# A change to a kernel

A Trainium2 kernel in Tile. Each change is traced through the code before it is run; then its result is given, and at the end why.

## The inputs

From the reference program:

~~~python
kernel_name = 'mk_adj_resnorm_d2_adj_512_c99611'
def setup_inputs(seed: int = 0):
    np.random.seed(seed)
    _w = jnp.asarray
    def _rec_inputs():
        import jax
        import jax.numpy as jnp
        _gk = jax.random.key(seed)
        x = -0.0002928 + 1 * jax.random.normal(jax.random.fold_in(_gk, 1), (128, 128, 512), jnp.float32)
        _a = jax.random.bernoulli(jax.random.fold_in(_gk, 2), 0.125, (128, 128, 128))
        adj = _a
        return x, adj
    x, adj = _rec_inputs()
    def _L0_gnn_setup():
        import jax, jax.numpy as jnp
        import numpy as np
        QUERY_DIM = 512
        HEADS = 4
        DIM_HEAD = 64
        INNER = HEADS * DIM_HEAD
        B, N = (4, 2048)
        key = jax.random.key(seed)
        ks = jax.random.split(key, 6)
        s = 1.0 / np.sqrt(QUERY_DIM)
        x = jax.random.normal(ks[0], (B, N, QUERY_DIM), dtype=jnp.float32)
        adjacency_mask = jax.random.randint(ks[1], (B, N, N), 0, 2) > 0
        Wq = jax.random.normal(ks[2], (QUERY_DIM, INNER), dtype=jnp.float32) * s
        Wk = jax.random.normal(ks[3], (QUERY_DIM, INNER), dtype=jnp.float32) * s
        Wv = jax.random.normal(ks[4], (QUERY_DIM, INNER), dtype=jnp.float32) * s
        Wo = jax.random.normal(ks[5], (INNER, QUERY_DIM), dtype=jnp.float32) * (1.0 / np.sqrt(INNER))
        bo = jnp.zeros((QUERY_DIM,), dtype=jnp.float32)
        return {'x': x, 'adjacency_mask': adjacency_mask, 'Wq': Wq, 'Wk': Wk, 'Wv': Wv, 'Wo': Wo, 'bo': bo}
    _L0_gnn_all = _L0_gnn_setup()
    _L0_gnn_in = {k: v for k, v in _L0_gnn_all.items() if k in ('Wq', 'Wk', 'Wv', 'Wo', 'bo', )}
    del _L0_gnn_all
    def _L1_gnn_setup():
        import jax, jax.numpy as jnp
        import numpy as np
        EMB = 512
        HEADS = 8
        HEAD_DIM = 64
        INNER = HEADS * HEAD_DIM
        B, S = (2, 2048)
        SCALE = HEAD_DIM ** (-0.5)
        MIN_SCORE = -1000000000.0
        LN_EPS = 1e-05
        key = jax.random.key(seed)
        ks = jax.random.split(key, 6)
        x = jax.random.normal(ks[0], (B, S, EMB), dtype=jnp.float32)
        graph_mask = jax.random.uniform(ks[1], (B, S, S)) < 0.05
        gamma = jnp.ones((EMB,), jnp.float32)
        beta = jnp.zeros((EMB,), jnp.float32)
        w_qkv = jax.random.normal(ks[2], (3 * INNER, EMB), jnp.float32) * EMB ** (-0.5)
        w_out = jax.random.normal(ks[3], (EMB, INNER), jnp.float32) * INNER ** (-0.5)
        b_out = jnp.zeros((EMB,), jnp.float32)
        return {'x': x, 'graph_mask': graph_mask, 'gamma': gamma, 'beta': beta, 'w_qkv': w_qkv, 'w_out': w_out, 'b_out': b_out}
    _L1_gnn_all = _L1_gnn_setup()
    _L1_gnn_in = {k: v for k, v in _L1_gnn_all.items() if k in ('gamma', 'beta', 'w_qkv', 'w_out', 'b_out', )}
    del _L1_gnn_all
    return {
        "x": x,
        "adj": adj,
        "L0_gnn_Wq": _L0_gnn_in["Wq"],
        "L0_gnn_Wk": _L0_gnn_in["Wk"],
        "L0_gnn_Wv": _L0_gnn_in["Wv"],
        "L0_gnn_Wo": _L0_gnn_in["Wo"],
        "L0_gnn_bo": _L0_gnn_in["bo"],
        "L1_gnn_gamma": _L1_gnn_in["gamma"],
        "L1_gnn_beta": _L1_gnn_in["beta"],
        "L1_gnn_w_qkv": _L1_gnn_in["w_qkv"],
        "L1_gnn_w_out": _L1_gnn_in["w_out"],
        "L1_gnn_b_out": _L1_gnn_in["b_out"],
    }
~~~

## The kernel

This version passes the check below.

~~~python
from contextlib import ExitStack
import numpy as np
import concourse.bass as bass
import concourse.tile as tile
from concourse import mybir
from concourse._compat import with_exitstack
from concourse.masks import make_identity
F32 = mybir.dt.float32
U8 = mybir.dt.uint8
AF = mybir.ActivationFunctionType
ALU = mybir.AluOpType
AX = mybir.AxisListType
PSUM = bass.MemoryType.PSUM
P = 128
D = 64
G = 2
EPS = 1e-5
NEG0 = -float(np.finfo(np.float32).max)
NEG1 = -1e9
SCALE = D ** -0.5
@with_exitstack
def kernel_body(ctx: ExitStack, tc: tile.TileContext, x, adj, wq, wk, wv, wo, bo,
                            gamma, beta, w_qkv, w_out, b_out, out):
    nc = tc.nc
    B, N, E = x.shape
    KC = E // P
    NG = B // G
    T = G * N
    INNER = (wq.shape[1], w_out.shape[1])
    HEADS = (INNER[0] // D, INNER[1] // D)
    const = ctx.enter_context(tc.tile_pool(name="const", bufs=1))
    one = ctx.enter_context(tc.tile_pool(name="one", bufs=1))
    two = ctx.enter_context(tc.tile_pool(name="two", bufs=2))
    three = ctx.enter_context(tc.tile_pool(name="three", bufs=3))
    four = ctx.enter_context(tc.tile_pool(name="four", bufs=4))
    dram = ctx.enter_context(tc.tile_pool(name="dram", bufs=2, space=bass.MemoryType.DRAM))
    ps_mm = ctx.enter_context(tc.tile_pool(name="ps_mm", bufs=6, space=PSUM))
    ps_st = ctx.enter_context(tc.tile_pool(name="ps_st", bufs=1, space=PSUM))
    ctx.enter_context(tc.manual_schedule())
    def mm_tile(name):
        return ps_mm.tile([P, 512], F32, tag="mm", name=name)
    later = []
    def flush(n=0):
        while len(later) > n:
            later.pop(0)()
    X, M = {}, {}
    def load(g):
        if g >= NG:
            return
        X[g] = four.tile([P, G, E], F32, tag="x", name=f"x_{g}")
        M[g] = four.tile([P, G, N], U8, tag="m", bufs=6, name=f"m_{g}")
        nc.sync.dma_start(X[g], x[g * G:(g + 1) * G].rearrange("b n e -> n b e"))
        nc.sync.dma_start(M[g], adj[g * G:(g + 1) * G].rearrange("b i j -> i b j"))
    load(0)
    ident = const.tile([P, P], F32, name="ident")
    make_identity(nc, ident)
    eye = const.tile([P, P], U8, name="eye")
    nc.vector.tensor_copy(eye, ident)
    mhalf = const.tile([P, 2], F32, name="mhalf")
    nc.gpsimd.memset(mhalf, -0.5)
    w0 = const.tile([P, KC, 3 * INNER[0]], F32, name="w0")
    for i, w in enumerate((wq, wk, wv)):
        nc.sync.dma_start(w0[:, :, i * INNER[0]:(i + 1) * INNER[0]],
                          w.rearrange("(c p) f -> p c f", p=P))
    nc.scalar.activation(w0[:, :, :INNER[0]], w0[:, :, :INNER[0]], AF.Copy, scale=SCALE)
    load(1)
    wo0 = const.tile([P, INNER[0] // P, E], F32, name="wo0")
    nc.sync.dma_start(wo0, wo.rearrange("(c p) f -> p c f", p=P))
    bias0 = const.tile([P, E], F32, name="bias0")
    nc.sync.dma_start(bias0, bo[None, :].to_broadcast([P, E]))
    bias1 = const.tile([P, E], F32, name="bias1")
    nc.sync.dma_start(bias1, b_out[None, :].to_broadcast([P, E]))
    w1 = const.tile([P, KC, 3 * INNER[1]], F32, name="w1")
    wo1 = const.tile([P, INNER[1] // P, E], F32, name="wo1")
    gb_raw = const.tile([2 * KC, P], F32, name="gb_raw")
    gb = const.tile([P, 2 * KC], F32, name="gb")
    setup = []
    def load_transposed(dst, src, name, scaled=0):
        rows, cols = src.shape
        raws = []
        for r in range(rows // P):
            if name == "w_qkv" and r < 8:
                raw = three.tile([P, cols], F32, tag="h", bufs=8, name=f"{name}_{r}")
            else:
                if r % 4 == 0:
                    four_rows = two.tile([P, 4, cols], F32, tag="qk1", name=f"{name}_{r}")
                raw = four_rows[:, r % 4]
            nc.sync.dma_start(raw, src[r * P:(r + 1) * P, :])
            raws.append(raw)
        def part(r):
            raw = raws[r]
            pt = mm_tile(f"{name}t_{r}")
            for c in range(cols // P):
                nc.tensor.transpose(pt[:, c * P:(c + 1) * P], raw[:, c * P:(c + 1) * P], ident)
            to = dst[:, :, r * P:(r + 1) * P]
            pt = pt.rearrange("p (c f) -> p c f", f=P)
            if r * P < scaled:
                nc.scalar.activation(to, pt, AF.Copy, scale=SCALE)
            elif r % 2:
                nc.scalar.copy(to, pt)
            else:
                nc.vector.tensor_copy(to, pt)
        setup.extend(lambda r=r: part(r) for r in range(rows // P))
    nc.sync.dma_start(gb_raw[:KC], gamma.rearrange("(c p) -> c p", p=P))
    nc.sync.dma_start(gb_raw[KC:], beta.rearrange("(c p) -> c p", p=P))
    def turn_gamma_beta():
        pt = mm_tile("gb_t")
        nc.tensor.transpose(pt[:, :2 * KC], gb_raw, ident[:2 * KC, :2 * KC])
        nc.vector.tensor_copy(gb, pt[:, :2 * KC])
    I1 = INNER[1]
    KH = KC // 2
    w1qk = w1[:, :, :2 * I1].rearrange("p c (t h f) -> p c t h f", t=2, h=2)
    w1v = w1[:, :, 2 * I1:].rearrange("p c (h f) -> p c h f", h=2)
    wsqk = const.tile([P, 3, KH, 2, I1 // 2], F32, name="wsqk")
    wsv = const.tile([P, 3, KH, I1 // 2], F32, name="wsv")
    def weight_sums():
        for w, ws in ((w1qk, wsqk), (w1v, wsv)):
            for c in range(KH):
                if w is w1qk:
                    b11, b12 = w[:, c, :, 0], w[:, c, :, 1]
                    b21, b22 = w[:, KH + c, :, 0], w[:, KH + c, :, 1]
                else:
                    b11, b12 = w[:, c, 0], w[:, c, 1]
                    b21, b22 = w[:, KH + c, 0], w[:, KH + c, 1]
                t2, t3, t4 = ws[:, 0, c], ws[:, 1, c], ws[:, 2, c]
                nc.vector.tensor_sub(t3, b22, b12)
                nc.vector.tensor_sub(b12, b12, b11)
                nc.vector.tensor_sub(t2, b22, b12)
                nc.vector.tensor_sub(t4, b21, t2)
    load_transposed(w1, w_qkv, "w_qkv", scaled=INNER[1])
    setup.append(turn_gamma_beta)
    load_transposed(wo1, w_out, "w_out")
    setup.append(weight_sums)
    W = (w0, w1)
    WO = (wo0, wo1)
    RATIO, H, XT, QK, V = {}, {}, {}, {}, {}
    def put(t, name):
        scr = dram.tile(list(t.shape), F32, tag=name.split("_")[0], name=name)
        nc.sync.dma_start(scr, t)
        return scr
    def fetch(dst, scr):
        src = scr.rearrange("(a r) q x -> r q a x", r=32)
        for q in range(4):
            nc.sync.dma_start(dst[32 * q:32 * q + 32], src[:, q])
    TURNED, SCR, RAW = {}, {}, {}
    def turn(l, g, b):
        if not 0 <= g < NG:
            return
        if b == 0:
            TURNED[l] = one.tile([P, 4, G * KC * 32], F32, tag=f"turned{l}", name=f"turned{l}_{g}")
        src = (X[g][:, b] if l == 0 else H[g, b]).rearrange("p (c a i) -> p a c i", a=4, i=32)
        if l == 0:
            dst = TURNED[l].rearrange("p a (i b c) -> p a b c i", b=G, c=KC)[:, :, b]
        else:
            dst = TURNED[l].rearrange("p a (b c i) -> p a b c i", b=G, c=KC)[:, :, b]
        nc.vector.transpose(dst, src)
        if b == G - 1:
            SCR[l] = put(TURNED[l], f"scr{l}_{g}")
    def arrive(l, g):
        if not 0 <= g < NG:
            return
        if l == 0:
            xT = XT[0, g] = two.tile([P, N, G, KC], F32, tag="xT0", name=f"xT0_{g}")
            fetch(xT.rearrange("p (a j) b c -> p a (j b c)", a=4), SCR[0])
        else:
            RAW[g] = one.tile([P, 4, G, KC, 32], F32, tag="raw", name=f"raw_{g}")
            fetch(RAW[g].rearrange("p a b c i -> p a (b c i)"), SCR[1])
    def first_transposed():
        xT = XT[0, 0] = two.tile([P, N, G, KC], F32, tag="xT0", name="xT0_0")
        for b in range(G):
            pt = mm_tile(f"xt_{b}")
            for c in range(KC):
                nc.tensor.transpose(pt[:, c * N:(c + 1) * N], X[0][:, b, c * P:(c + 1) * P], ident)
            (nc.scalar.copy, nc.vector.tensor_copy)[b](xT[:, :, b].rearrange("p n c -> p c n"),
                                                       pt.rearrange("p (c n) -> p c n", c=KC))
    def finish(g):
        if not 0 <= g < NG:
            return
        raw = RAW[g]
        xT = XT[1, g] = one.tile([P, KC, T], F32, tag="xT1", name=f"xT1_{g}")
        for c in range(KC):
            nc.scalar.activation(xT[:, c, :].rearrange("p (b a j) -> p b a j", b=G, a=4),
                                 raw[:, :, :, c, :].rearrange("p a b j -> p b a j"),
                                 AF.Identity, bias=gb[:, KC + c:KC + c + 1], scale=gb[:, c:c + 1])
        xs = one.tile([P, 4, KH, N], F32, tag="xs", name=f"xs_{g}")
        a = xT.rearrange("p (h c) (b n) -> p b h c n", h=2, b=2)
        s1, s2, s3, s4 = (xs[:, i] for i in range(4))
        for o, a0, a1, op in ((s1, a[:, 1, 0], a[:, 1, 1], ALU.add),
                              (s2, s1, a[:, 0, 0], ALU.subtract),
                              (s3, a[:, 0, 0], a[:, 1, 0], ALU.subtract),
                              (s4, a[:, 0, 1], s2, ALU.subtract)):
            nc.gpsimd.tensor_tensor(o, a0, a1, op=op)
        XS[g] = xs
    XS, ACC, EV = {}, {}, {}
    INTO = {1: ("a", True), 2: ("c", True), 6: ("a", False), 5: ("f", True), 7: ("a", False),
            4: ("a", False), 3: ("f", False)}
    def product(kind, g, i):
        if not 0 <= g < NG:
            return
        xT = XT[1, g].rearrange("p (h c) (b n) -> p b h c n", h=2, b=2)
        xs = XS[g]
        left = {1: xT[:, 0, 0], 2: xT[:, 0, 1], 3: xs[:, 3], 4: xT[:, 1, 1], 5: xs[:, 0],
                6: xs[:, 1], 7: xs[:, 2]}[i]
        w, ws = (w1qk, wsqk) if kind == "qk" else (w1v, wsv)
        def right(c):
            return {1: lambda: w[:, c, :, 0] if kind == "qk" else w[:, c, 0],
                    2: lambda: w[:, KH + c, :, 0] if kind == "qk" else w[:, KH + c, 0],
                    3: lambda: w[:, KH + c, :, 1] if kind == "qk" else w[:, KH + c, 1],
                    4: lambda: ws[:, 2, c], 5: lambda: w[:, c, :, 1] if kind == "qk" else w[:, c, 1],
                    6: lambda: ws[:, 0, c], 7: lambda: ws[:, 1, c]}[i]()
        which, first = INTO[i]
        if first and which == "c":
            ACC[kind, which] = mm_tile(f"{kind}{which}_{g}")
        elif first:
            ACC[kind, which] = ps_st.tile([P, 512], F32, tag=which, name=f"{kind}{which}_{g}")
        acc = ACC[kind, which]
        if kind == "qk":
            todo = [(acc[:, (t * 2 + j) * P:(t * 2 + j + 1) * P], right(c)[:, t, j * P:(j + 1) * P],
                     left[:, c], c) for t in range(2) for j in range(2) for c in range(KH)]
        else:
            todo = [(acc[:, :I1 // 2], left[:, c], right(c), c) for c in range(KH)]
        for n, (o, lhsT, rhs, c) in enumerate(todo):
            nc.tensor.matmul(o, lhsT, rhs, start=first and n == 0, stop=n == len(todo) - 1,
                             skip_group_check=True)
        taken(kind, g, i, acc)
    def taken(kind, g, i, acc):
        if i == 1:
            if kind == "qk":
                QK[1, g] = two.tile([P, 2 * I1 // P, T], F32, tag="qk1", name=f"qk1_{g}")
            else:
                V[1, g] = two.tile([P, G, I1], F32, tag="v1", name=f"v1_{g}")
        n = 512 if kind == "qk" else I1 // 2
        src = acc[:, :n]
        def whole(b, h):
            if kind == "qk":
                return QK[1, g].rearrange("p (t h j) n -> p t h j n", t=2, h=2)[:, :, h, :, b * N:(b + 1) * N]
            return V[1, g][:, b, h * n:(h + 1) * n]
        def like(ap, b, h):
            return ap.rearrange("p (t j n) -> p t j n", t=2, j=2) if kind == "qk" else ap
        if i in (1, 6, 7):
            e = one.tile([P, 512], F32, tag=f"e{i}", name=f"e{kind}{i}_{g}")[:, :n]
            EV[kind, i] = e
            nc.scalar.copy(e, src)
        elif i == 4:
            nc.scalar.copy(whole(1, 0), like(src, 1, 0))
        if i in (2, 3):
            b, h, e = (0, 0, EV[kind, 1]) if i == 2 else (0, 1, EV[kind, 6])
            nc.vector.tensor_add(whole(b, h), like(src, b, h), like(e, b, h))
        elif i == 7:
            f = ACC[kind, "f"][:, :n]
            nc.vector.tensor_add(whole(1, 1), like(f, 1, 1), like(EV[kind, 7], 1, 1))
    def chunk(l, g, n):
        if not 0 <= g < NG:
            return
        xT = XT[l, g]
        I = INNER[l]
        nq = I // P
        if n == 0:
            QK[l, g] = two.tile([P, 2 * nq, T], F32, tag=f"qk{l}", name=f"qk{l}_{g}")
            V[l, g] = two.tile([P, G, I], F32, tag=f"v{l}", name=f"v{l}_{g}")
        pm = mm_tile(f"p{l}_{g}_{n}")
        if n < nq:
            for f in (2 * n, 2 * n + 1):
                for c in range(KC):
                    o = pm[:, (f % 2) * T:(f % 2 + 1) * T]
                    nc.tensor.matmul(o.rearrange("p (b n) -> p b n", b=G),
                                     W[l][:, c, f * P:(f + 1) * P],
                                     xT[:, :, :, c].rearrange("p n b -> p b n"),
                                     start=(c == 0), stop=(c == KC - 1))
            dst = QK[l, g][:, 2 * n:2 * n + 2, :]
            src = pm.rearrange("p (f t) -> p f t", t=T)
        else:
            b = n - nq
            for c in range(KC):
                nc.tensor.matmul(pm[:, :I], xT[:, :, b, c], W[l][:, c, 2 * I:3 * I],
                                 start=(c == 0), stop=(c == KC - 1))
            dst, src = V[l, g][:, b, :], pm[:, :I]
        if (n + l) % 2:
            nc.scalar.copy(dst, src)
        else:
            nc.vector.tensor_copy(dst, src)
    SM, SUM, PT, AT, XB = {}, {}, {}, {}, {}
    def members(k):
        s, b = divmod(k, G)
        return [(l, g, b) for l, g in ((0, s - 1), (1, s - 3)) if 0 <= g < NG]
    def scores(k):
        both = members(k)
        made = []
        for l, g, b in both:
            H_ = HEADS[l]
            qk = QK[l, g]
            ps = [mm_tile(f"sc{l}_{g}_{b}_{s}").rearrange("p (k n) -> p k n", n=N) for s in range(2)]
            t = slice(b * N, (b + 1) * N)
            for h in range(H_):
                r = slice((h % 2) * D, (h % 2 + 1) * D)
                nc.tensor.matmul(ps[h % 2][:, h // 2, :], qk[r, h // 2, t],
                                 qk[r, H_ // 2 + h // 2, t], start=True, stop=True)
            made.append(ps)
        for (l, g, b), ps in zip(both, made):
            K = HEADS[l] // 2
            mask = M[g][:, b, :]
            if l == 1:
                m1 = two.tile([P, N], U8, tag="m1", name=f"m1_{g}_{b}")
                nc.vector.tensor_tensor(m1, mask, eye, op=ALU.max)
                mask = m1
            sm = two.tile([P, 2, K, N], F32, tag=f"sm{l}", bufs=1, name=f"sm{l}_{g}_{b}")
            nc.gpsimd.memset(sm, (NEG0, NEG1)[l])
            for s in range(2):
                nc.vector.copy_predicated(sm[:, s], mask[:, None, :].to_broadcast([P, K, N]),
                                          ps[s][:, :K, :])
            nmax = three.tile([P, 2, K], F32, tag=f"nmax{l}", name=f"nmax{l}_{g}_{b}")
            nc.vector.tensor_reduce(nmax, sm, AX.X, ALU.max, negate=True)
            total = three.tile([P, 2, K], F32, tag=f"total{l}", name=f"total{l}_{g}_{b}")
            SM[l, g, b], SUM[l, g, b] = sm, total
            later.append(lambda sm=sm, nmax=nmax, total=total, K=K: exps(sm, nmax, total, K))
        flush(1)
    def exps(sm, nmax, total, K):
        for s in range(2):
            for k in range(K):
                nc.scalar.activation(sm[:, s, k, :], sm[:, s, k, :], AF.Exp, bias=nmax[:, s, k:k + 1],
                                     accum_out=total[:, s, k:k + 1])
    def normalised(k):
        for l, g, b in members(k):
            K = HEADS[l] // 2
            sm = SM[l, g, b]
            rec = three.tile([P, 2, K], F32, tag=f"rec{l}", name=f"rec{l}_{g}_{b}")
            nc.vector.reciprocal(rec, SUM.pop((l, g, b)))
            nc.gpsimd.tensor_tensor(sm, sm, rec[:, :, :, None].to_broadcast([P, 2, K, N]),
                                    op=ALU.mult)
    def blocks(k):
        both = members(k)
        if not both:
            return
        slots = {0: (0, HEADS[0]), 1: (HEADS[0], HEADS[0] + HEADS[1])}
        t = one.tile([P, 4, sum(HEADS), 32], F32, tag="turned", name=f"turned_{k}")
        pT = one.tile([P, 4, sum(HEADS), 32], F32, tag="pT", name=f"pT_{k}")
        for l, g, b in both:
            lo, hi = slots[l]
            sm = SM.pop((l, g, b)).rearrange("p s k (q r) -> p q (s k) r", r=32)
            nc.vector.transpose(t[:, :, lo:hi, :], sm)
            PT[l, g, b] = pT[:, :, lo:hi, :]
        lo, hi = slots[both[0][0]][0], slots[both[-1][0]][1]
        t, pT = (u[:, :, lo:hi, :].rearrange("p a h i -> p a (h i)") for u in (t, pT))
        SCR["p"] = pT, put(t, f"scrp{hi - lo}_{k}")
    def probs_arrive(k):
        if members(k):
            fetch(*SCR["p"])
    def attend(k):
        both = members(k)
        if not both:
            return
        for l, g, b in both:
            K = HEADS[l] // 2
            pT, v = PT.pop((l, g, b)), V[l, g]
            pm = mm_tile(f"av{l}_{g}_{b}")
            for h in range(HEADS[l]):
                s, kk = h % 2, h // 2
                o = pm[s * D:(s + 1) * D, kk * N:(kk + 1) * N]
                nc.tensor.matmul(o.rearrange("p (a r) -> p a r", r=32),
                                 v[:, b, h * D:(h + 1) * D], pT[:, :, s * K + kk, :],
                                 start=True, stop=True)
            AT[l, g, b] = two.tile([P, INNER[l]], F32, tag=f"aT{l}", name=f"aT{l}_{g}_{b}")
            nc.scalar.copy(AT[l, g, b], pm[:, :INNER[l]])
    def addend(l, k):
        for _, g, b in [m for m in members(k) if m[0] == l]:
            if l == 0:
                xin = X[g][:, b, :]
            else:
                xin = H.pop((g, b))
                nc.scalar.activation(xin, xin, AF.Copy, scale=RATIO.pop((g, b)))
            nc.gpsimd.tensor_tensor(xin, xin, (bias0, bias1)[l], op=ALU.add)
            XB[l, g, b] = xin
    def residual(l, k):
        for _, g, b in [m for m in members(k) if m[0] == l]:
            aT = AT.pop((l, g, b))
            nk = INNER[l] // P
            pm = mm_tile(f"o{l}_{g}_{b}")
            for c in range(nk):
                nc.tensor.matmul(pm, aT[:, c * P:(c + 1) * P], WO[l][:, c, :],
                                 start=(c == 0), stop=(c == nk - 1))
            if l == 0:
                y = three.tile([P, E], F32, tag="h", bufs=8, name=f"h_{g}_{b}")
            else:
                y = two.tile([P, E], F32, tag="y", name=f"y_{g}_{b}")
            nc.vector.tensor_add(y, pm, XB.pop((l, g, b)))
            st = three.tile([P, nc.vector.BN_STATS_DIM], F32, tag="st", name="st")
            nc.vector.bn_stats(st, y)
            mv = three.tile([P, nc.vector.BN_AGGR_DIM], F32, tag="mv", name=f"mv{l}_{g}_{b}")
            nc.vector.bn_aggr(mv, st)
            n = 2 - l
            ve = three.tile([P, 2], F32, tag="ve", name="ve")
            nc.gpsimd.tensor_scalar_add(ve[:, 0:1], mv[:, 1:2], EPS)
            if l == 0:
                nc.gpsimd.tensor_scalar(ve[:, 1:2], mv[:, 1:2], 1.0 + EPS, EPS * EPS,
                                        op0=ALU.mult, op1=ALU.add)
            r = three.tile([P, 2], F32, tag="rstd", name="rstd")
            nc.gpsimd.tensor_tensor(r[:, :n], ve[:, :n], mhalf[:, :n], op=ALU.pow)
            if l == 0:
                ratio = three.tile([P, 1], F32, tag="ratio", bufs=10, name=f"ratio_{g}_{b}")
                nc.gpsimd.tensor_scalar(ratio, ve[:, 1:2], r[:, 0:1], r[:, 1:2], op0=ALU.mult,
                                        op1=ALU.mult)
                RATIO[g, b] = ratio
            later.append(lambda: norms(l, g, b, y, mv, r))
    def norms(l, g, b, y, mv, r):
        n = 1 - l
        nc.vector.tensor_scalar(y, y, mv[:, 0:1], r[:, n:n + 1], op0=ALU.subtract, op1=ALU.mult)
        if l == 0:
            H[g, b] = y
        else:
            nc.sync.dma_start(out[g * G + b], y)
    def step(s):
        def c(n):
            chunk(0, s, n)
        def p(kind, *which, g=s - 2):
            for i in which:
                product(kind, g, i)
            if setup:
                setup.pop(0)()
        k = 2 * s
        scores(k)
        addend(0, k - 1)
        c(0)
        flush()
        p("", g=-1)
        attend(k - 1)
        normalised(k)
        addend(1, k - 1)
        turn(0, s + 1, 0)
        turn(0, s + 1, 1)
        c(1)
        p("", g=-1)
        arrive(0, s + 1)
        residual(0, k - 1)
        blocks(k)
        p("v", 1, 2, g=s - 3)
        flush()
        turn(1, s - 2, 1)
        probs_arrive(k)
        arrive(1, s - 2)
        p("v", 6, 5, g=s - 3)
        residual(1, k - 1)
        p("v", 7, g=s - 3)
        flush()
        p("v", 4, 3, g=s - 3)
        load(s + 2)
        k += 1
        scores(k)
        addend(0, k - 1)
        finish(s - 2)
        c(2)
        flush()
        attend(k - 1)
        normalised(k)
        addend(1, k - 1)
        p("qk", 1)
        residual(0, k - 1)
        blocks(k)
        p("qk", 2)
        flush()
        turn(1, s - 1, 0)
        probs_arrive(k)
        p("qk", 6, 5, 7)
        residual(1, k - 1)
        p("qk", 4)
        flush()
        p("qk", 3)
        c(3)
    first_transposed()
    for s in range(NG + 3):
        step(s)
    assert not setup
    k = 2 * (NG + 3) - 1
    attend(k)
    addend(1, k)
    residual(1, k)
    flush()
_INS = ['x', 'adj', 'L0_gnn_Wq', 'L0_gnn_Wk', 'L0_gnn_Wv', 'L0_gnn_Wo', 'L0_gnn_bo', 'L1_gnn_gamma',
        'L1_gnn_beta', 'L1_gnn_w_qkv', 'L1_gnn_w_out', 'L1_gnn_b_out']
_OUTS = [((128, 128, 512), 'float32')]
def kernel(**inputs):
    import numpy as _np
    import concourse.bacc as _bacc
    import concourse.tile as _tile
    from concourse import mybir as _mybir
    from concourse.bass_utils import run_bass_kernel_spmd as _run
    nc = _bacc.Bacc("TRN2", target_bir_lowering=False, num_devices=1)
    arrays, args = {}, []
    for name in _INS:
        a = _np.ascontiguousarray(inputs[name])
        arrays[f"in_{name}_dram"] = a
        args.append(nc.dram_tensor(f"in_{name}_dram", a.shape, _mybir.dt.from_np(a.dtype), kind="ExternalInput").ap())
    for i, (shape, dtype) in enumerate(_OUTS):
        dt = _mybir.dt.from_np(_np.dtype(dtype))
        args.append(nc.dram_tensor(f"out_{i}_dram", shape, dt, kind="ExternalOutput").ap())
    with _tile.TileContext(nc) as tc:
        kernel_body(tc, *args)
    r = _run(nc, [arrays], core_ids=[0])
    got = tuple(r.results[0][f"out_{i}_dram"] for i in range(len(_OUTS)))
    return got[0]
~~~

## The check

Each version is built for the chip and then run in the instruction-level simulator with its race detector on. The run must end, and the outputs must be finite and agree with the reference within bounds. A version can fail by a data race, a semaphore race, a deadlock, NaN or inf, wrong values, a read of memory that it has not written, or a refusal by the build. The simulator fills memory that was never written with NaN and refuses most reads of bytes that still belong to an earlier tile. Tile gives a tile its slot at its first write; tiles of one tag take their slots in the order in which the code first writes them, while other ready work may be reordered; a deadlock over slots is found when the kernel is built.

## Change 1, to the kernel above

~~~diff
--- before.py
+++ after.py
@@ -148,35 +148,35 @@
             return
         if b == 0:
             TURNED[l] = one.tile([P, 4, G * KC * 32], F32, tag=f"turned{l}", name=f"turned{l}_{g}")
-        src = (X[g][:, b] if l == 0 else H[g, b]).rearrange("p (c a i) -> p a c i", a=4, i=32)
-        if l == 0:
-            dst = TURNED[l].rearrange("p a (i b c) -> p a b c i", b=G, c=KC)[:, :, b]
-        else:
-            dst = TURNED[l].rearrange("p a (b c i) -> p a b c i", b=G, c=KC)[:, :, b]
-        nc.vector.transpose(dst, src)
+        src = X[g][:, b] if l == 0 else H[g, b]
+        nc.vector.transpose(TURNED[l].rearrange("p a (b c i) -> p a b c i", b=G, c=KC)[:, :, b],
+                            src.rearrange("p (c a i) -> p a c i", a=4, i=32))
         if b == G - 1:
             SCR[l] = put(TURNED[l], f"scr{l}_{g}")
     def arrive(l, g):
         if not 0 <= g < NG:
             return
-        if l == 0:
-            xT = XT[0, g] = two.tile([P, N, G, KC], F32, tag="xT0", name=f"xT0_{g}")
-            fetch(xT.rearrange("p (a j) b c -> p a (j b c)", a=4), SCR[0])
-        else:
-            RAW[g] = one.tile([P, 4, G, KC, 32], F32, tag="raw", name=f"raw_{g}")
-            fetch(RAW[g].rearrange("p a b c i -> p a (b c i)"), SCR[1])
+        RAW[l] = one.tile([P, 4, G, KC, 32], F32, tag=f"raw{l}", name=f"raw{l}_{g}")
+        fetch(RAW[l].rearrange("p a b c i -> p a (b c i)"), SCR[l])
     def first_transposed():
-        xT = XT[0, 0] = two.tile([P, N, G, KC], F32, tag="xT0", name="xT0_0")
+        xT = XT[0, 0] = one.tile([P, KC, T], F32, tag="xT0", name="xT0_0")
         for b in range(G):
             pt = mm_tile(f"xt_{b}")
             for c in range(KC):
                 nc.tensor.transpose(pt[:, c * N:(c + 1) * N], X[0][:, b, c * P:(c + 1) * P], ident)
-            (nc.scalar.copy, nc.vector.tensor_copy)[b](xT[:, :, b].rearrange("p n c -> p c n"),
+            (nc.scalar.copy, nc.vector.tensor_copy)[b](xT[:, :, b * N:(b + 1) * N],
                                                        pt.rearrange("p (c n) -> p c n", c=KC))
+    def in_order(g):
+        if not 0 <= g < NG:
+            return
+        xT = XT[0, g] = one.tile([P, KC, T], F32, tag="xT0", name=f"xT0_{g}")
+        for b in range(G):
+            nc.scalar.copy(xT[:, :, b * N:(b + 1) * N].rearrange("p c (a j) -> p a c j", a=4),
+                           RAW[0][:, :, b])
     def finish(g):
         if not 0 <= g < NG:
             return
-        raw = RAW[g]
+        raw = RAW[1]
         xT = XT[1, g] = one.tile([P, KC, T], F32, tag="xT1", name=f"xT1_{g}")
         for c in range(KC):
             nc.scalar.activation(xT[:, c, :].rearrange("p (b a j) -> p b a j", b=G, a=4),
@@ -187,8 +187,8 @@
         s1, s2, s3, s4 = (xs[:, i] for i in range(4))
         for o, a0, a1, op in ((s1, a[:, 1, 0], a[:, 1, 1], ALU.add),
                               (s2, s1, a[:, 0, 0], ALU.subtract),
-                              (s3, a[:, 0, 0], a[:, 1, 0], ALU.subtract),
-                              (s4, a[:, 0, 1], s2, ALU.subtract)):
+                              (s4, a[:, 0, 1], s2, ALU.subtract),
+                              (s3, a[:, 0, 0], a[:, 1, 0], ALU.subtract)):
             nc.gpsimd.tensor_tensor(o, a0, a1, op=op)
         XS[g] = xs
     XS, ACC, EV = {}, {}, {}
@@ -237,18 +237,15 @@
             return V[1, g][:, b, h * n:(h + 1) * n]
         def like(ap, b, h):
             return ap.rearrange("p (t j n) -> p t j n", t=2, j=2) if kind == "qk" else ap
-        if i in (1, 6, 7):
+        if i in (1, 5, 6):
             e = one.tile([P, 512], F32, tag=f"e{i}", name=f"e{kind}{i}_{g}")[:, :n]
             EV[kind, i] = e
             nc.scalar.copy(e, src)
         elif i == 4:
             nc.scalar.copy(whole(1, 0), like(src, 1, 0))
-        if i in (2, 3):
-            b, h, e = (0, 0, EV[kind, 1]) if i == 2 else (0, 1, EV[kind, 6])
-            nc.vector.tensor_add(whole(b, h), like(src, b, h), like(e, b, h))
-        elif i == 7:
-            f = ACC[kind, "f"][:, :n]
-            nc.vector.tensor_add(whole(1, 1), like(f, 1, 1), like(EV[kind, 7], 1, 1))
+        elif i in (2, 3, 7):
+            b, h, e = {2: (0, 0, 1), 3: (0, 1, 6), 7: (1, 1, 5)}[i]
+            nc.vector.tensor_add(whole(b, h), like(src, b, h), like(EV[kind, e], b, h))
     def chunk(l, g, n):
         if not 0 <= g < NG:
             return
@@ -263,16 +260,14 @@
             for f in (2 * n, 2 * n + 1):
                 for c in range(KC):
                     o = pm[:, (f % 2) * T:(f % 2 + 1) * T]
-                    nc.tensor.matmul(o.rearrange("p (b n) -> p b n", b=G),
-                                     W[l][:, c, f * P:(f + 1) * P],
-                                     xT[:, :, :, c].rearrange("p n b -> p b n"),
+                    nc.tensor.matmul(o, W[l][:, c, f * P:(f + 1) * P], xT[:, c, :],
                                      start=(c == 0), stop=(c == KC - 1))
             dst = QK[l, g][:, 2 * n:2 * n + 2, :]
             src = pm.rearrange("p (f t) -> p f t", t=T)
         else:
             b = n - nq
             for c in range(KC):
-                nc.tensor.matmul(pm[:, :I], xT[:, :, b, c], W[l][:, c, 2 * I:3 * I],
+                nc.tensor.matmul(pm[:, :I], xT[:, c, b * N:(b + 1) * N], W[l][:, c, 2 * I:3 * I],
                                  start=(c == 0), stop=(c == KC - 1))
             dst, src = V[l, g][:, b, :], pm[:, :I]
         if (n + l) % 2:
@@ -419,57 +414,59 @@
         k = 2 * s
         scores(k)
         addend(0, k - 1)
-        c(0)
-        flush()
-        p("", g=-1)
+        residual(1, k - 2)
+        p("qk", 4, g=s - 3)
+        flush(1)
         attend(k - 1)
         normalised(k)
         addend(1, k - 1)
+        flush()
         turn(0, s + 1, 0)
         turn(0, s + 1, 1)
+        c(0)
+        p("", g=-1)
+        blocks(k)
+        arrive(0, s + 1)
+        residual(0, k - 1)
         c(1)
         p("", g=-1)
-        arrive(0, s + 1)
-        residual(0, k - 1)
-        blocks(k)
-        p("v", 1, 2, g=s - 3)
+        probs_arrive(k)
+        p("v", 1, 5, g=s - 3)
         flush()
         turn(1, s - 2, 1)
-        probs_arrive(k)
+        p("v", 2, 6, g=s - 3)
         arrive(1, s - 2)
-        p("v", 6, 5, g=s - 3)
-        residual(1, k - 1)
-        p("v", 7, g=s - 3)
-        flush()
-        p("v", 4, 3, g=s - 3)
+        p("v", 3, 7, g=s - 3)
         load(s + 2)
         k += 1
         scores(k)
         addend(0, k - 1)
-        finish(s - 2)
+        residual(1, k - 2)
         c(2)
-        flush()
+        flush(1)
+        p("v", 4, g=s - 3)
         attend(k - 1)
         normalised(k)
         addend(1, k - 1)
+        flush()
+        finish(s - 2)
+        c(3)
+        blocks(k)
+        residual(0, k - 1)
+        in_order(s + 1)
         p("qk", 1)
-        residual(0, k - 1)
-        blocks(k)
-        p("qk", 2)
+        probs_arrive(k)
         flush()
         turn(1, s - 1, 0)
-        probs_arrive(k)
-        p("qk", 6, 5, 7)
-        residual(1, k - 1)
-        p("qk", 4)
-        flush()
-        p("qk", 3)
-        c(3)
+        p("qk", 5)
+        p("qk", 2, 6)
+        p("qk", 3, 7)
     first_transposed()
     for s in range(NG + 3):
         step(s)
     assert not setup
     k = 2 * (NG + 3) - 1
+    residual(1, k - 1)
     attend(k)
     addend(1, k)
     residual(1, k)
~~~

### Trace

1. Hunks in order.
- `turn`: layer 0 writes `turned0` in the `(b c i)` order of layer 1.
- `arrive`: both layers fetch into `RAW[l]`, tags `raw0` and `raw1`, pool `one`, [P,4,G,KC,32].
- `first_transposed`, new `in_order`: `xT0` moves to pool `one` (1 slot), shape [P,KC,T], filled by ScalarE from `RAW[0]`.
- `finish`: reads `RAW[1]`; s4 comes before s3.
- `taken`: copies to SBUF after products 1, 5, 6 (tag `e5` replaces `e7`); adds after 2, 3, 7. `INTO` is not touched.
- `chunk`: operands `xT[:, c, :]` and `xT[:, c, b*N:(b+1)*N]`.
- `step`: product order 1,5,2,6,3,7,4; `residual(1, k-2)`; `flush(1)`; qk product 4 moves into the next step. PSUM tags `a`, `f`, `mm`.
- Tail: an extra `residual(1, k-1)`.

2. Layer 0 layout. `turn` swaps 32x32 blocks: `turned0[32B+i, a, b, c, j] = x[32B+j, b, c*128+a*32+i]`. `fetch` views the scratch as `(a r) q x -> r q a x` and writes `dst[32q+r, a, x] = scr[32a+r, q, x]`, so `RAW[0][32q+r, a, b, c, j]` holds token 32a+j, feature c*128+32q+r. `in_order` copies `RAW[0][:, :, b]` (a, c, j) to `p c (a j) -> p a c j`, giving `xT[p, c, b*N+32a+j]`. Both are SBUF operands of ScalarE with three free dims. `chunk` reads `xT[:, c, :]` as [128, 256] into a 256-column half of `pm`, and `xT[:, c, b*N:(b+1)*N]` as a [128,128] stationary operand. The indices agree with `first_transposed`.

3. Who writes `xT0` before its readers? `first_transposed` writes `XT[0,0]`; step 0 reads it in c(0), c(1), c(2), c(3). `arrive(0, 1)` fills `raw0` in the first half of step 0, and `in_order(1)` is traced after `c(3)`, so the single slot is released by readers that precede it in the code. At s = 63, `in_order(64)` returns at once since NG = 64. `raw0` is read by `in_order(s+1)` before the next `arrive(0, s+2)`. `RAW[1]` is written by `arrive(1, s-2)` and read by `finish(s-2)` in the same step.

4. Is the single `xT1`/`xs` slot free when `finish(s-2)` writes it? The readers for group s-3 in step s are `p("qk", 4, g=s-3)` at the top of the step and the v products, the last being `p("v", 4, g=s-3)`, traced before `finish(s-2)`. `XS` and `XT` are keyed by g, so these reads name the right tiles. s4 needs s2, which is written one instruction earlier on GpSimd and tracked as a tile dependency.

5. Space per partition. `xT0` falls from 2 x 4 KiB to 4 KiB, `raw0` adds 4 KiB, `raw1` replaces `raw`, and `e5` replaces `e7` at 2 KiB. The SBUF total is unchanged. PSUM stays at 6 + 1 + 1 = 8 banks.

6. Delayed `residual(1, ·)`. `attend(k-1)` writes `aT1` for k-1 after `residual(1, k-2)` has popped that of k-2, so at most 2 are live in pool `two`. `XB[1,g,b]` is set by `addend(1, k-1)` and popped one half-step later. For tag `h` (8 slots): `h_0_0` is member k = 2, written by `residual(0, 2)` in half-step 3; as layer 1 it is member k = 6, last read by `residual(1, 6)` in half-step 8, ahead of `residual(0, 7)`. Tiles 2 to 6 are live then, below 8. The tail has k = 133; step 66 covered `residual(1, 130)` and `residual(1, 131)`; the tail covers 132 and 133, group 63.

7. Deferred work. In a half-step `scores(k)` queues exps0 and exps1 and `flush(1)` runs exps0. `residual(1, k-2)` queues norms1; `flush(1)` then runs exps1 before `normalised(k)`. In step 1, k = 2 has one member and `residual(1, 0)` has none, so the queue holds exps0 alone: `scores` ends in `flush(1)` with length 1 and leaves it; the later `flush(1)` leaves it too. `normalised(2)` is then traced before the exps.

8. Following step 7. `normalised(2)` executes `nc.vector.reciprocal(rec, SUM.pop((l, g, b)))` on `total0_0_0`. The only writer of that tile is `accum_out=total[:, s, k:k + 1]` in `exps`, which is still in `later`; it is traced at the `flush()` after `addend(1, k - 1)`. In the passing version a full `flush()` stood between `c(0)` and `normalised(k)`. Is the queue longer than assumed at k = 2? Step 0 has `members(0)` and `members(1)` empty (g = -1 and -3), `members(-1)` and `members(-2)` have s = -1 and are empty, and step 0 ends with `flush()` calls; `p(...)` only pops `setup`. In step 1, `addend(0, 1)` and `p("qk", 4, g=-2)` queue nothing. The length is exactly 1 at both `flush(1)` calls, and `while len(later) > n` is false. So the reciprocal reads a [128, 2, 2] fp32 tile whose first write comes after it in trace order, ordered behind the read as a write after read. The same happens for k = 3, 4, 5; at k = 6, 7 both members exist but `residual(1, 4)` and `residual(1, 5)` are empty, so exps1 remains queued and `total1` is read unwritten as well. Only from k = 8 does the count of step 7 hold. The kernel has no line that gives `total0_0_0` data, or its slot, before this read.

9. Strassen accumulation against the unchanged `INTO`. Bank `a` receives products 1, 6, 7, 4 and bank `f` receives 5, 3. Order 1,5,2,6,3,7,4: `e1` = P1, `e5` = P5, block (0,0) = P2 + P1, `e6` = P1+P6, block (0,1) = (P5+P3) + (P1+P6), block (1,1) = (P1+P6+P7) + P5, block (1,0) = P1+P6+P7+P4. The passing version forms the same sums; it had to read `f` before product 3, and `e5` now keeps P5 by a copy traced before product 3. `ACC["qk","a"]` is finished by product 4 at the top of the next step, before `p("v", 1, ...)` takes tag `a`; `ACC["v","a"]` is finished by `p("v", 4)` before `p("qk", 1)`.

10. Late blocks. `whole(1, 0)` of `QK[1, g]` serves b = 1, read by `scores(2s+1)` after the qk product 4 of step s = g+3; `scores(2s)` reads only b = 0 columns. `V[1, g][:, 1]` is read by `attend(2s+1)` in the following step, and b = 0 by `attend(2s)` after products 2 and 3. The 18 `setup` entries pop at 10 `p` calls per step and end in step 1, before `finish(0)` and the first product in step 2.

11. Weighing. Steps 2 to 6, 9 and 10 close. The one fault is in step 8: it follows from Python trace order, so it holds on every schedule, and it is met in step 1 at `normalised(2)`. A tile with no write has no slot yet, and how the builder treats a read of such a tile is not printed, so a refusal at build is possible; NaN from the reciprocal would follow if the read were let through. On the printed lines, the first event is a read of `total0_0_0` before anything writes it, and the forecast is failure by that read.

Verdict before the run: it reads memory that it has not written, or goes out of bounds (chance of passing: 3 in 100).

### Result

The version read memory that it had not written, or went out of bounds.

~~~text
RuntimeError: Attempt to read data for sbuf tensor total0_0_0_284 (id: 43) accessed memory that's uninitialized
~~~

## Trying a fix

Step 8 found this: `total0_0_0_284` is the `total0_0_0` whose reciprocal `normalised(2)` traces before its exps. Both `flush(1)` calls in `step` may keep one entry only if `residual(1, k - 2)` queued norms, so from k = 8; earlier they must empty the queue.

~~~diff
--- before.py
+++ after.py
@@ -417,5 +417,5 @@
         residual(1, k - 2)
         p("qk", 4, g=s - 3)
-        flush(1)
+        flush(int(k - 2 >= 3 * G))
         attend(k - 1)
         normalised(k)
@@ -444,5 +444,5 @@
         residual(1, k - 2)
         c(2)
-        flush(1)
+        flush(int(k - 2 >= 3 * G))
         p("v", 4, g=s - 3)
         attend(k - 1)
~~~

For k = 2 to 7 the count is 0, so every exps is traced before `normalised(k)`; from k = 8 to 133 one norms entry stays and exps1 still runs. No tile or slot is added, and the order from k = 8 on is unchanged. The remaining risk is a later fault that the first read hid, in the moved products or the single `xT0` slot; their readers all precede the next write in the code. Chance of passing: 88 in 100.

The patched version passed the check.

The run confirms that the uninitialised read is gone and that no second fault shows in the simulator; the patched version was not run on a chip. The patch cures the fault and gives up no part of the change: from k = 8 the `norms` entry still stays deferred. The bound `3 * G` writes the `s - 3` of `members` a second time, so a larger lag has to raise the bound in both lines. Neither edited line was tested alone.

## Why change 1 failed

The rule comes from the code and the message: a read traced before the tile's first write finds bytes that the tile has not written. In the original kernel the full `flush()` after `c(0)`, and in the second half-step the one after `c(2)`, protected this read. By the code a chip would be harmed too (not run): the reciprocal would take stale SBUF bytes, and raw scores would be scaled by them before `Exp`.

The trace in hindsight. Step 8 decided it: it counted `later` at k = 2 and named the tile that the run then reported. Its range holds on a recount: k = 2 to 5 have one member and no `norms` in the queue at `flush(1)`; k = 6 and 7 have two members while `residual(1, 4)` and `residual(1, 5)` are empty; from k = 8 the count is right. Step 10 miscounted: the changed `step` makes 11 `p` calls, not 10. Its conclusion stands, since the 18 `setup` entries still end in step 1. Step 1 is loose on `xT0`: only `in_order` fills it from `RAW[0]`, while `first_transposed` fills `xT0_0` from PSUM on ScalarE and VectorE. Step 11 left a refusal at build open as a guess; the result settles it, since the report is an uninitialised read. The trace named no second fault, and the patched version passed with the layouts and product order of steps 2 to 6, 9 and 10.

To carry over. When a full drain of a deferred-work list becomes a partial one such as `flush(1)`, count the list's length in the trips where some producers queue nothing, such as the prologue and the epilogue, and check that each deferred writer is traced before its reader.
